# A change to a kernel

A Trainium2 kernel in Tile for eight cores. Each change is traced through the code before it is run; then its result is given, and at the end why.

## The inputs

From the reference program:

~~~python
kernel_name = 'mk_macaron_d2_jaxref_r8_4f1001'
~~~

The reference program's inputs, by name, type and shape, before any split over the cores:

~~~text
L0_attn_hidden_states: bfloat16 [4, 1024, 256]
L0_attn_Wq: bfloat16 [2048, 256]
L0_attn_bq: bfloat16 [2048]
L0_attn_Wk: bfloat16 [512, 256]
L0_attn_bk: bfloat16 [512]
L0_attn_Wv: bfloat16 [512, 256]
L0_attn_bv: bfloat16 [512]
L0_attn_Wo: bfloat16 [256, 2048]
L0_ffn_weight: bfloat16 [256, 256]
L0_ffn_bias: bfloat16 [256]
L1_attn_w_qkv: bfloat16 [256, 6144]
L1_attn_w_out: bfloat16 [2048, 256]
L1_ffn_Wr: bfloat16 [256, 1]
L1_ffn_br: bfloat16 [1]
L1_ffn_W1: bfloat16 [256, 1024]
L1_ffn_b1: bfloat16 [1024]
L1_ffn_W2: bfloat16 [1024, 256]
L1_ffn_b2: bfloat16 [256]
~~~

## The kernel

This version passes the check below.

~~~python
from concourse import mybir, bass
from concourse.kernels.custom_comms.operand import DstId, get_peer_info, remote_transfer
from concourse.libnrt import PhysicalAddress
from concourse.masks import make_identity
from concourse.replica_groups import logical_to_physical_core_id
F32 = mybir.dt.float32
BF = mybir.dt.bfloat16
HF = mybir.dt.float16
AF = mybir.ActivationFunctionType
OP = mybir.AluOpType
AX = mybir.AxisListType
MAGIC = 12582912.0
POOL = mybir.EngineType.Pool
SC = 1.0 / 128.0**0.5
LO_SUM, HI_SUM = 1e-25, 1e30
def input_shard_spec():
    return {
        "L0_attn_hidden_states": (("core_a", "core_b"), "hbm", None),
        "L1_attn_w_out": ("hbm", None),
    }
def kernel(tc, ins, outs):
    nc = tc.nc
    ins = {k: v.ap() for k, v in ins.items()}
    V, S, G, PE = nc.vector, nc.scalar, nc.gpsimd, nc.tensor
    with (
        tc.sbuf_pool(name="wp", bufs=1) as wp,
        tc.sbuf_pool(name="rot", bufs=2) as rot,
        tc.psum_pool(name="pm", bufs=4) as psM,
    ):
        bpc = tc.sbuf_pool(name="bp", bufs=1)
        bp = bpc.__enter__()
        pqc = tc.psum_pool(name="pq", bufs=4)
        psQ = pqc.__enter__()
        def mid(dt=F32):
            return psM.tile([128, 512 if dt == F32 else 1024], dt, name="mid")
        x_in = ins["L0_attn_hidden_states"].flatten().rearrange("(p j f) -> p j f", p=128, j=4)
        xin = wp.tile([128, 4, 256], BF, name="xin")
        nc.sync.dma_start(out=xin[:, 0:2], in_=x_in[:, 0:2])
        nc.scalar.dma_start(out=xin[:, 2:4], in_=x_in[:, 2:4])
        wfn = bp.tile([128, 2, 256], BF, name="wfn")
        nc.gpsimd.dma_start(out=wfn[:], in_=ins["L0_ffn_weight"].rearrange("(k p) d -> p k d", p=128))
        bfr = wp.tile([1, 256], BF, name="bfr")
        nc.scalar.dma_start(out=bfr[:], in_=ins["L0_ffn_bias"].unsqueeze(0))
        def load(pool, name, shape, src, tag=None):
            t = pool.tile(shape, BF, name=name, tag=tag or name)
            nc.sync.dma_start(out=t[:], in_=src)
            return t
        wkn = load(bp, "wkn", [128, 4, 256], ins["L0_attn_Wk"].rearrange("(k p) d -> p k d", p=128))
        wvn = load(bp, "wvn", [128, 4, 256], ins["L0_attn_Wv"].rearrange("(k p) d -> p k d", p=128))
        bkr = load(bp, "bkr", [128, 512], ins["L0_attn_bk"].unsqueeze(0).to_broadcast([128, 512]))
        bvr = load(bp, "bvr", [128, 512], ins["L0_attn_bv"].unsqueeze(0).to_broadcast([128, 512]))
        smalls = load(wp, "smalls", [16, 128], ins["L0_attn_bq"].rearrange("(k p) -> k p", p=128))
        wqn = load(bp, "wqn", [128, 16, 256], ins["L0_attn_Wq"].rearrange("(k p) d -> p k d", p=128), tag="t8b")
        won = load(bp, "won", [128, 2, 2048], ins["L0_attn_Wo"].rearrange("(k p) d -> p k d", p=128), tag="t8")
        smallb1 = load(wp, "smallb1", [8, 128], ins["L1_ffn_b1"].rearrange("(k p) -> k p", p=128))
        smallwr = load(wp, "smallwr", [2, 128], ins["L1_ffn_Wr"].rearrange("(k p) o -> k (p o)", p=128))
        brr = load(wp, "brr", [1, 1], ins["L1_ffn_br"].unsqueeze(0))
        b2r = load(wp, "b2r", [1, 256], ins["L1_ffn_b2"].unsqueeze(0))
        w1 = load(wp, "w1", [128, 2, 1024], ins["L1_ffn_W1"].rearrange("(k p) d -> p k d", p=128))
        w2 = load(wp, "w2", [128, 8, 256], ins["L1_ffn_W2"].rearrange("(k p) d -> p k d", p=128))
        wqkv = wp.tile([128, 2, 3, 1024], BF, name="wqkv")
        half = nc.sync.partition_id() % 2
        for k in range(2):
            for c in range(3):
                nc.sync.dma_start(
                    out=wqkv[:, k, c, :],
                    in_=ins["L1_attn_w_qkv"][k * 128 : (k + 1) * 128, bass.ds(half * 1024 + c * 2048, 1024)],
                )
        wout = load(wp, "wout", [128, 8, 256], ins["L1_attn_w_out"].rearrange("(k p) d -> p k d", p=128))
        idb = wp.tile([128, 128], BF, name="idb")
        make_identity(nc, idb[:])
        nhalf = wp.tile([128, 8], F32, name="nhalf")
        G.memset(nhalf[:], -0.5)
        idh = wp.tile([128, 128], HF, name="idh")
        G.tensor_copy(idh[:], idb[:])
        onesf = wp.tile([128, 128], F32, name="onesf")
        G.memset(onesf[:], 1.0)
        onesb = wp.tile([128, 128], BF, name="onesb")
        G.memset(onesb[:], 1.0)
        ones128 = wp.tile([128, 128], BF, name="ones128")
        G.memset(ones128[:], 1.0 / 128.0)
        warmr = wp.tile([128, 512], BF, name="warmr")
        G.memset(warmr[:], 0.5)
        phalf = wp.tile([128, 1], F32, name="phalf")
        G.memset(phalf[:], 0.5)
        econst = wp.tile([128, 4], F32, name="econst")
        G.memset(econst[:], 2.718281828459045)
        magic = wp.tile([128, 1], F32, name="magic")
        G.memset(magic[:], MAGIC)
        kvrecv = wp.tile([128, 516], F32, name="kvrecv")
        lcD = wp.tile([128, 2, 8], F32, name="lcD")
        lcF = wp.tile([128, 2, 8], F32, name="lcF")
        esD = wp.tile([128, 2], F32, name="esD")
        esF = wp.tile([128, 2], F32, name="esF")
        yTall = wp.tile([128, 2, 2, 512], HF, name="yTall")
        precv = wp.tile([128, 4, 256], F32, name="precv")
        ev = wp.tile([128, 4, 8, 256], BF, name="ev")
        def ln_stats(x, pre=None, post=None):
            st = rot.tile([128, 4, 6], F32, name="st")
            mv = rot.tile([128, 4, 2], F32, name="mv")
            ve = rot.tile([128, 4], F32, name="ve")
            rstd = rot.tile([128, 4], F32, name="rstd")
            def finish(j0):
                V.tensor_scalar(ve[:, j0 : j0 + 2].unsqueeze(2), mv[:, j0 : j0 + 2, 1:2], 1e-5, None, op0=OP.add)
                G.tensor_tensor(rstd[:, j0 : j0 + 2], ve[:, j0 : j0 + 2], nhalf[:, 0:2], op=OP.pow)
            with tc.manual_schedule(engines={mybir.EngineType.DVE}):
                if pre:
                    pre(0)
                    pre(1)
                V.bn_stats(st[:, 0, :], x[:, 0, :])
                V.bn_stats(st[:, 1, :], x[:, 1, :])
                if pre:
                    pre(2)
                else:
                    V.bn_stats(st[:, 2, :], x[:, 2, :])
                V.bn_aggr(mv[:, 0, :], st[:, 0, :])
                V.bn_aggr(mv[:, 1, :], st[:, 1, :])
                if pre:
                    pre(3)
                    finish(0)
                    V.bn_stats(st[:, 2, :], x[:, 2, :])
                else:
                    finish(0)
                V.bn_stats(st[:, 3, :], x[:, 3, :])
                V.bn_aggr(mv[:, 2, :], st[:, 2, :])
                V.bn_aggr(mv[:, 3, :], st[:, 3, :])
                finish(2)
                if post:
                    post(mv, rstd)
            return mv, rstd
        def warm(bank, n, after=None):
            w = bank()
            lhs = onesb[:, 0:1]
            if after is not None:
                lhs = rot.tile([128, 1], BF, name="tok", bufs=4)[:]
                V.tensor_copy(lhs, after)
            for _ in range(n):
                PE.matmul(w[0:1, 0:512], lhs, warmr[:], start=True, stop=True)
        def ln_T(x, yT, bank=None, n=0, pre=None, tile=None):
            y = rot.tile([128, 4, 256], HF, name="y")
            def post(mv, rstd):
                for j in range(4):
                    V.tensor_scalar(y[:, j, :], x[:, j, :], mv[:, j, 0:1], rstd[:, j : j + 1], op0=OP.subtract, op1=OP.mult)
            mv, rstd = ln_stats(x, pre, post)
            if n:
                warm(bank, n, x[:, 2, 0:1])
            for j in range(4):
                tp = tile() if tile else mid(HF)
                for k in range(2):
                    PE.transpose(tp[:, k * 128 : k * 128 + 128], y[:, j, k * 128 : k * 128 + 128], idh[:])
                S.copy(yT[:, :, j * 128 : j * 128 + 128], tp[:, 0:256].rearrange("p (k t) -> p k t", k=2))
                if n and j % 2:
                    warm(bank, 1 if j == 1 else 2)
            return mv, rstd
        def ffnq_front(x, hook=None, bank=None, wpost=None):
            nmean = rot.tile([128, 4], F32, name="nmean")
            def post(mv, rstd):
                V.tensor_scalar(nmean[:].unsqueeze(2), mv[:, :, 0:1], -1.0, None, op0=OP.mult)
                if wpost:
                    wpost()
            mv, rstd = ln_stats(x, post=post)
            if bank:
                warm(bank, 5, mv[:, 3, 0:1])
            xb = rot.tile([128, 4, 256], F32, name="xb", bufs=1)
            xc = rot.tile([128, 4, 256], F32, name="xc", bufs=1)
            am = rot.tile([128, 4], F32, name="am")
            xs = rot.tile([128, 4], F32, name="xs")
            qs = rot.tile([128, 4], F32, name="qs")
            xq = rot.tile([128, 4, 256], BF, name="xq", bufs=1)
            xqT = rot.tile([128, 4, 256], BF, name="xqT", bufs=1)
            for j0 in (0, 2):
                sl = slice(j0, j0 + 2)
                for j in (j0, j0 + 1):
                    S.activation(xc[:, j, :], x[:, j, :], AF.Identity, bias=nmean[:, j : j + 1])
            if hook:
                hook()
            for j0 in (0, 2):
                sl = slice(j0, j0 + 2)
                V.tensor_reduce(am[:, sl], xc[:, sl, :], axis=AX.X, op=OP.max, apply_absolute_value=True)
                V.tensor_tensor(am[:, sl], am[:, sl], rstd[:, sl], op=OP.mult)
                V.tensor_scalar(xs[:, sl], am[:, sl], 1.0 / 127.0, 1e-12, op0=OP.mult, op1=OP.max)
                V.reciprocal(qs[:, sl], xs[:, sl])
                V.tensor_tensor(qs[:, sl], qs[:, sl], rstd[:, sl], op=OP.mult)
                if bank:
                    warm(bank, 4 if j0 == 0 else 1, qs[:, j0 : j0 + 1])
                for j in (j0, j0 + 1):
                    S.activation(xc[:, j, :], xc[:, j, :], AF.Identity, scale=qs[:, j : j + 1], bias=magic[:])
                    V.tensor_scalar(xq[:, j, :], xc[:, j, :], MAGIC, 127.0, op0=OP.subtract, op1=OP.min)
                G.tensor_tensor(xb[:, sl], x[:, sl], bfb[:].unsqueeze(1).to_broadcast([128, 2, 256]), op=OP.add)
            for j in range(4):
                tp = mid(BF)
                for k in range(2):
                    PE.transpose(tp[:, k * 128 : k * 128 + 128], xq[:, j, k * 128 : k * 128 + 128], idb[:])
                S.copy(xqT[:, j, :], tp[:, 0:256])
            return xqT, xs, xb
        def ffnq_back(xqT, xs, xb):
            xn = rot.tile([128, 4, 256], F32, name="xn", bufs=3)
            for j in range(4):
                ap = mid()
                for i, (k, hl) in enumerate(((0, 0), (1, 0), (0, 1), (1, 1))):
                    PE.matmul(ap[:, 0:256], xqT[:, j, k * 128 : k * 128 + 128], wqT2[:, hl, k, :], start=i == 0, stop=i == 3)
                V.scalar_tensor_tensor(xn[:, j, :], ap[:, 0:256], xs[:, j : j + 1], xb[:, j, :], op0=OP.mult, op1=OP.add)
            return xn
        pe_order = tc.manual_schedule(engines={mybir.EngineType.PE, mybir.EngineType.Activation, POOL})
        pe_order.__enter__()
        bfb = wp.tile([128, 256], F32, name="bfb")
        def bias_half():
            tp = mid()
            PE.matmul(tp[:, 0:256], onesb[0:1, :], bfr[:], start=True, stop=True)
            S.activation(bfb[:], tp[:, 0:256], AF.Copy, scale=0.5)
        wkvT = bp.tile([128, 2, 1024], BF, name="wkvT")
        wqT = bp.tile([128, 2, 2048], BF, name="wqT")
        bq = wp.tile([128, 16], F32, name="bq")
        bq1 = wp.tile([128, 16], F32, name="bq1")
        def tr_kv(kd):
            tp = mid(BF)
            for i in range(8):
                src = wkn if i < 4 else wvn
                PE.transpose(tp[:, i * 128 : i * 128 + 128], src[:, i % 4, kd * 128 : kd * 128 + 128], idb[:])
            S.copy(wkvT[:, kd, :], tp[:])
        def tr_q(q, kd):
            tp = mid(BF)
            for i in range(8):
                PE.transpose(tp[:, i * 128 : i * 128 + 128], wqn[:, q * 8 + i, kd * 128 : kd * 128 + 128], idb[:])
            S.copy(wqT[:, kd, q * 1024 : q * 1024 + 1024], tp[:])
        wam = wp.tile([128, 2], F32, name="wam")
        wsc = wp.tile([128, 2], F32, name="wsc")
        winv = wp.tile([128, 2], F32, name="winv")
        wscH = wp.tile([128, 2], F32, name="wscH")
        wqf = bp.tile([128, 2, 256], F32, name="wqf")
        wqi = bp.tile([128, 2, 256], BF, name="wqi")
        whl = bp.tile([128, 2, 2, 256], BF, name="whl")
        wqT2 = wp.tile([128, 2, 2, 256], BF, name="wqT2")
        def quant_w():
            V.tensor_scalar(wsc[:], wam[:], 1e-8, 1.0 / 127.0, op0=OP.max, op1=OP.mult)
            V.reciprocal(winv[:], wsc[:])
            V.tensor_scalar(wscH[:], wsc[:], 0.5, None, op0=OP.mult)
            bias_half()
            for k in range(2):
                S.activation(wqf[:, k, :], wfn[:, k, :], AF.Identity, scale=winv[:, k : k + 1], bias=magic[:])
        frontA = ffnq_front(
            xin, quant_w, wpost=lambda: V.tensor_reduce(wam[:], wfn[:], axis=AX.X, op=OP.max, apply_absolute_value=True)
        )
        for k in range(2):
            V.tensor_scalar(wqi[:, k, :], wqf[:, k, :], MAGIC, 127.0, op0=OP.subtract, op1=OP.min)
            V.tensor_scalar(whl[:, 0, k, :], wqi[:, k, :], wscH[:, k : k + 1], None, op0=OP.mult)
            V.scalar_tensor_tensor(whl[:, 1, k, :], wqi[:, k, :], wscH[:, k : k + 1], whl[:, 0, k, :], op0=OP.mult, op1=OP.subtract)
        tp = mid(BF)
        for hl in range(2):
            for ko in range(2):
                for kd in range(2):
                    o = hl * 512 + kd * 256 + ko * 128
                    PE.transpose(tp[:, o : o + 128], whl[:, hl, ko, kd * 128 : kd * 128 + 128], idb[:])
        V.tensor_copy(wqT2[:].rearrange("p a b c -> p (a b c)"), tp[:])
        tr_kv(0)
        x = ffnq_back(*frontA)
        tr_kv(1)
        tr_q(0, 0)
        tr_q(0, 1)
        tr_q(1, 0)
        tr_q(1, 1)
        tp = mid(BF)
        PE.transpose(tp[:, 0:16], smalls[:], idb[0:16, 0:16])
        V.tensor_copy(bq[:], tp[:, 0:16])
        V.tensor_scalar(bq1[:], tp[:, 0:16], 1.0, None, op0=OP.add)
        woT = bp.tile([128, 16, 256], BF, name="woT", tag="t8b")
        def tr_o(q, evac):
            tp = mid(BF)
            for i in range(4):
                for ko in range(2):
                    h = q * 4 + i
                    PE.transpose(tp[:, i * 256 + ko * 128 : i * 256 + ko * 128 + 128], won[:, ko, h * 128 : h * 128 + 128], idb[:])
            evac(woT[:, q * 4 : q * 4 + 4, :].rearrange("p a b -> p (a b)"), tp[:])
        tr_o(0, S.copy)
        G.memset(ev[:].bitcast(F32), 0.0)
        rhl = bp.tile([128, 4, 128], BF, name="rhl")
        G.memset(rhl[:], 0.0)
        sel = bp.tile([128, 16, 128], BF, name="sel")
        sel0 = wp.tile([128, 16], BF, name="sel0")
        G.tensor_tensor(sel0[:], idb[:, 0:16], idb[:, 16:32], op=OP.add)
        G.tensor_copy(sel[:], sel0[:].unsqueeze(2).to_broadcast([128, 16, 128]))
        pe_order.__exit__(None, None, None)
        def prep_late():
            brb = wp.tile([128, 1], F32, name="brb")
            tp = mid()
            PE.matmul(tp[:, 0:1], onesb[0:1, :], brr[:], start=True, stop=True)
            S.copy(brb[:], tp[:, 0:1])
            b1 = wp.tile([128, 8], F32, name="b1")
            wrr = wp.tile([128, 2, 128], BF, name="wrr")
            tp = mid(BF)
            PE.transpose(tp[:, 16:24], smallb1[:], idb[0:8, 0:8])
            PE.transpose(tp[:, 24:26], smallwr[:], idb[0:2, 0:2])
            S.copy(b1[:], tp[:, 16:24])
            S.copy(wrr[:], tp[:, 24:26].unsqueeze(2).to_broadcast([128, 2, 128]))
            return brb, b1, wrr
        def prep_shift():
            ssq = wp.tile([128, 2, 2], F32, name="ssq")
            for c in range(2):
                for k in range(2):
                    junk = rot.tile([128, 1024], BF, name="e2")
                    S.activation(junk[:], wqkv[:, k, c, :], AF.Square, bias=zero1[:], accum_out=ssq[:, k, c : c + 1])
            tp = mid()
            for k in range(2):
                PE.matmul(tp[:, 0:2], onesf[:], ssq[:, k, :], start=k == 0, stop=k == 1)
            sst = wp.tile([128, 2], F32, name="sst")
            S.copy(sst[:], tp[:, 0:2])
            negc = wp.tile([128, 1], F32, name="negc")
            G.tensor_tensor(negc[:], sst[:, 0:1], sst[:, 1:2], op=OP.mult)
            G.tensor_tensor(negc[:], negc[:], phalf[:], op=OP.pow)
            G.tensor_scalar(negc[:], negc[:], -3.2 / 1024.0, 0.0, op0=OP.mult, op1=OP.add)
            return negc
        groups = [list(range(8))]
        with tc.collective(
            replica_groups=groups,
            shared_outs=[kvrecv[:], lcD[:], lcF[:], esD[:], esF[:], yTall[:], precv[:], ev[:]],
            sems=11,
        ) as cc:
            def p2p(k, dst, src):
                for arm in tc.SwitchCoreId([POOL], n=128):
                    r = arm.logical % 8
                    peer = PhysicalAddress.from_phys(logical_to_physical_core_id(arm.logical - r + (r ^ 1)))
                    info = get_peer_info(arm.pa, peer)
                    cc.remote_dma_fused(
                        [
                            remote_transfer(
                                dst_ids=[DstId(rid=peer.rid, pnc=peer.pnc)],
                                dma_engine_mask=info.peer_dma_mask,
                                remote_sem=cc.sems[k].sem,
                                src=src,
                                dst=dst,
                            )
                        ]
                    )
                cc.wait_inc(cc.sems[k], 16, acquire=[dst])
            pe_order = tc.manual_schedule(engines={mybir.EngineType.PE})
            pe_order.__enter__()
            yB = bp.tile([128, 2, 512], HF, name="yB")
            ln_T(x, yB)
            sk = bp.tile([128, 4, 512], BF, name="sk")
            vB = bp.tile([128, 4, 512], BF, name="vB")
            sq = bp.tile([128, 16, 512], BF, name="sq")
            def kv_proj(j):
                kp = mid()
                vp = mid()
                for o, pp in ((0, kp), (512, vp)):
                    for k in range(2):
                        PE.matmul(pp[:], yB[:, k, j * 128 : j * 128 + 128], wkvT[:, k, o : o + 512], start=k == 0, stop=k == 1 and o > 0)
                    if o == 0:
                        PE.matmul(pp[:], ones128[:], bkr[:], start=False, stop=True)
                e = rot.tile([128, 512], BF, name="e", bufs=4)
                S.activation(e[:], kp[:], AF.Exp)
                V.tensor_tensor(vB[:, j, :], vp[:], bvr[:], op=OP.add)
                V.tensor_scalar(e[:], e[:], 1.0, None, op0=OP.min)
                V.scalar_tensor_tensor(sk[:, j, :], kp[:], 0.0, e[:], op0=OP.max, op1=OP.add)
            def q_head(h):
                qp = psQ.tile([128, 512], F32, name="qp")
                for k in range(2):
                    PE.matmul(qp[:], wqT[:, k, h * 128 : h * 128 + 128], yB[:, k, :], start=k == 0, stop=k == 1)
                e = rot.tile([128, 512], BF, name="e", bufs=4)
                S.activation(e[:], qp[:], AF.Exp, bias=bq[:, h : h + 1])
                V.tensor_scalar(e[:], e[:], 1.0, None, op0=OP.min)
                V.scalar_tensor_tensor(sq[:, h, :], qp[:], bq1[:, h : h + 1], e[:], op0=OP.add, op1=OP.max)
            def q_pair(p):
                q_head(2 * p)
                q_head(2 * p + 1)
            def norm_half(c, fill):
                nT = mid()
                for j in range(4):
                    for i in range(8):
                        h = c * 8 + i
                        PE.matmul(nT[:, j * 8 + i : j * 8 + i + 1], sq[:, h, j * 128 : j * 128 + 128], ksc[:, h // 4 : h // 4 + 1], start=True, stop=True)
                nr = rot.tile([128, 4, 8], F32, name="nr")
                V.tensor_scalar(nr[:].rearrange("p a b -> p (a b)"), nT[:, 0:32], 1e-6, None, op0=OP.add)
                V.reciprocal(nr[:], nr[:])
                V.tensor_copy(rhl[:, :, c * 8 : c * 8 + 8], nr[:])
                V.tensor_tensor(rhl[:, :, 16 + c * 8 : 24 + c * 8], nr[:], rhl[:, :, c * 8 : c * 8 + 8], op=OP.subtract)
                fill()
                tp = mid(BF)
                for j in range(4):
                    PE.transpose(tp[:, j * 128 : j * 128 + 128], rhl[:, j, :], idb[:])
                rT = bp.tile([128, 512], BF, name="rT", bufs=2)
                V.tensor_copy(rT[:], tp[:, 0:512])
                return rT
            def m_pair(p):
                mp = mid()
                for hh in range(2):
                    h = 2 * p + hh
                    PE.matmul(mp[:, hh * 256 : hh * 256 + 256], kvT[:, h // 4, :], woT[:, h, :], start=True, stop=True)
                S.copy(M[:, 2 * p : 2 * p + 2, :].rearrange("p a b -> p (a b)"), mp[:])
            def scale_pair(p, rT):
                for h in (2 * p, 2 * p + 1):
                    rb = psQ.tile([128, 512], F32, name="qp")
                    PE.matmul(rb[:], sel[:, h, :], rT[:], start=True, stop=True)
                    V.tensor_tensor(sq[:, h, :], sq[:, h, :], rb[:], op=OP.mult)
            def out_pair(p):
                for i in range(2):
                    for j in range(4):
                        h = 2 * p + i
                        PE.matmul(
                            acc[j // 2][:, (j % 2) * 256 : (j % 2) * 256 + 256], sq[:, h, j * 128 : j * 128 + 128], M[:, h, :],
                            start=h == 0 and j % 2 == 0, stop=h == 15 and j % 2 == 1,
                        )
            for j in range(4):
                if j < 3:
                    tr_o(j + 1, S.copy)
                kv_proj(j)
            q_pair(0)
            q_pair(1)
            ksp = mid()
            for g in range(4):
                for j in range(4):
                    PE.matmul(ksp[:, g : g + 1], sk[:, j, g * 128 : g * 128 + 128], onesb[:, 0:1], start=j == 0, stop=j == 3)
            kvp = mid()
            for g in range(4):
                for j in range(4):
                    PE.matmul(
                        kvp[:, g * 128 : g * 128 + 128],
                        vB[:, j, g * 128 : g * 128 + 128],
                        sk[:, j, g * 128 : g * 128 + 128],
                        start=j == 0,
                        stop=j == 3,
                    )
            kvs = bp.tile([128, 516], F32, name="kvs")
            S.copy(kvs[:, 512:516], ksp[:, 0:4])
            S.copy(kvs[:, 0:512], kvp[:])
            p2p(0, kvrecv[:], kvs[:])
            q_pair(2)
            q_pair(3)
            kvT = bp.tile([128, 4, 128], BF, name="kvT")
            ksc = bp.tile([128, 4], BF, name="ksc")
            V.tensor_tensor(ksc[:], kvs[:, 512:516], kvrecv[:, 512:516], op=OP.add)
            V.tensor_tensor(kvT[:].rearrange("p a b -> p (a b)"), kvs[:, 0:512], kvrecv[:, 0:512], op=OP.add)
            M = bp.tile([128, 16, 256], BF, name="M", tag="t8")
            q_pair(4)
            rT = norm_half(0, lambda: (q_pair(5), [m_pair(p) for p in range(4)]))
            acc = [mid() for _ in range(2)]
            scale_pair(0, rT)
            q_pair(6)
            scale_pair(1, rT)
            q_pair(7)
            out_pair(0)
            scale_pair(2, rT)
            rT1 = norm_half(1, lambda: (scale_pair(3, rT), out_pair(1), [m_pair(p) for p in range(4, 8)], out_pair(2)))
            zero1 = wp.tile([128, 1], F32, name="zero1")
            V.tensor_scalar(zero1[:], rT1[:, 0:1], 0.0, None, op0=OP.mult)
            for p in range(4, 8):
                scale_pair(p, rT1)
                out_pair(p - 1)
            out_pair(7)
            brb, b1, wrr = prep_late()
            xB = rot.tile([128, 4, 256], F32, name="xn", bufs=3)
            for j in range(4):
                V.tensor_tensor(xB[:, j, :], x[:, j, :], acc[j // 2][:, (j % 2) * 256 : (j % 2) * 256 + 256], op=OP.add)
            x = xB
            def qbank():
                return psQ.tile([128, 512], F32, name="qp")
            warm(qbank, 6)
            x = ffnq_back(*ffnq_front(x, bank=qbank))
            pe_order.__exit__(None, None, None)
            negc = prep_shift()
            def moe(x, lcx, es, sem0, last, pool, pre=None):
                def bank():
                    return pool.tile([128, 512], F32, name="qp")
                gj = rot.tile([128, 1], F32, name="gj")
                S.activation(gj[:], (psend if last else x)[:, 0, 0:1], AF.Gelu)
                order = tc.manual_schedule(engines={mybir.EngineType.PE})
                order.__enter__()
                yT = rot.tile([128, 2, 512], HF, name="yT")
                acc = [mid() for _ in range(4)]
                for j in range(4):
                    PE.matmul(acc[j][:, 0:256], onesb[0:1, :], b2r[:], start=True, stop=False)
                mv, rstd = ln_T(x, yT, bank, 6, pre, lambda: pool.tile([128, 1024], HF, name="qp"))
                lp = bank()
                for k in range(2):
                    PE.matmul(lp[:], wrr[:, k, :], yT[:, k, :], start=k == 0, stop=k == 1)
                lcp = bank()
                for j in range(4):
                    for k in range(2):
                        PE.matmul(lcp[:, j : j + 1], yT[:, k, j * 128 : j * 128 + 128], wrr[:, k, 0:1], start=k == 0, stop=k == 1)
                lall = rot.tile([128, 512], F32, name="lall", bufs=1)
                S.activation(lall[:], lp[:], AF.Identity, bias=brb[:])
                lc = lcx[:, 0, 0:4]
                V.tensor_scalar(lc, lcp[:, 0:4], brb[:], None, op0=OP.add)
                V.reduce_max(lcx[:, 0, 4:5], lall[:], axis=AX.X)
                p2p(sem0, lcx[:, 1, 0:5], lcx[:, 0, 0:5])
                hT = rot.tile([128, 8, 512], BF, name="hT", bufs=1)
                def up(f):
                    hp = bank()
                    for k in range(2):
                        PE.matmul(hp[:], w1[:, k, f * 128 : f * 128 + 128], yT[:, k, :], start=k == 0, stop=k == 1)
                    S.activation(hT[:, f, :], hp[:], AF.Gelu, bias=b1[:, f : f + 1])
                def down(f):
                    for j in range(4):
                        PE.matmul(acc[j][:, 0:256], hT[:, f, j * 128 : j * 128 + 128], w2[:, f, :], start=False, stop=f == 7)
                def count(hf):
                    for i in range(4):
                        cm = rot.tile([128, 512], BF, name="cm", bufs=8)
                        V.tensor_scalar(cm[:], lall[:], lcx[:, hf, i : i + 1], None, op0=OP.is_lt)
                        for j in range(4):
                            PE.matmul(
                                cnt[:, j : j + 1], cm[:, j * 128 : j * 128 + 128], onesb[:, 0:1],
                                start=hf == 0 and i == 0 and j == 0, stop=hf == 1 and i == 3 and j == 3,
                            )
                up(0)
                up(1)
                up(2)
                down(0)
                up(3)
                cnt = bank()
                count(0)
                nmx = rot.tile([128, 1], F32, name="nmx")
                V.tensor_tensor(nmx[:], lcx[:, 0, 4:5], lcx[:, 1, 4:5], op=OP.max)
                e4 = rot.tile([128, 4], F32, name="e4")
                V.tensor_scalar(e4[:], lc, nmx[:], None, op0=OP.subtract)
                G.tensor_tensor(e4[:], econst[:], e4[:], op=OP.pow)
                down(1)
                up(4)
                down(2)
                count(1)
                up(5)
                down(3)
                up(6)
                down(4)
                em = rot.tile([128, 4], F32, name="em")
                V.scalar_tensor_tensor(em[:], cnt[:, 0:4], 127.5, e4[:], op0=OP.is_lt, op1=OP.mult)
                es1 = rot.tile([128, 1], F32, name="es1")
                V.reduce_sum(es1[:], em[:], axis=AX.X)
                dp = bank()
                PE.matmul(dp[:, 0:1], onesf[:], es1[:], start=True, stop=True)
                V.tensor_copy(es[:, 0:1], dp[:, 0:1])
                p2p(sem0 + 1, es[:, 1:2], es[:, 0:1])
                up(7)
                down(5)
                down(6)
                down(7)
                order.__exit__(None, None, None)
                ca = rot.tile([128, 4], F32, name="ca")
                cb = rot.tile([128, 4], F32, name="cb")
                V.tensor_scalar(ca[:], rstd[:], 0.5, None, op0=OP.mult)
                V.scalar_tensor_tensor(cb[:].unsqueeze(2), mv[:, :, 0:1], -1.0, ca[:].unsqueeze(2), op0=OP.mult, op1=OP.mult)
                V.tensor_scalar(ca[:], ca[:], 1.0, None, op0=OP.add)
                base = rot.tile([128, 4, 256], F32, name="base", bufs=1)
                for j in range(4):
                    V.tensor_scalar(base[:, j, :], x[:, j, :], ca[:, j : j + 1], cb[:, j : j + 1], op0=OP.mult, op1=OP.add)
                rd = rot.tile([128, 1], F32, name="rd")
                V.tensor_tensor(rd[:], es[:, 0:1], es[:, 1:2], op=OP.add)
                V.reciprocal(rd[:], rd[:])
                wt = rot.tile([128, 4], F32, name="wt")
                V.tensor_scalar(wt[:], em[:], rd[:], 0.5, op0=OP.mult, op1=OP.mult)
                if last:
                    xo = rot.tile([128, 4, 256], BF, name="xo", bufs=1)
                else:
                    xo = rot.tile([128, 4, 256], F32, name="xn", bufs=3)
                for j in range(4):
                    V.scalar_tensor_tensor(xo[:, j, :], acc[j][:, 0:256], wt[:, j : j + 1], base[:, j, :], op0=OP.mult, op1=OP.add)
                    if last:
                        for arm in tc.SwitchCoreId([POOL], n=128):
                            r = arm.logical % 8
                            root = PhysicalAddress.from_phys(logical_to_physical_core_id(arm.logical - r))
                            info = get_peer_info(arm.pa, root)
                            n = bin(info.peer_dma_mask).count("1")
                            cc.remote_dma_fused(
                                [
                                    remote_transfer(
                                        dst_ids=[DstId(rid=root.rid, pnc=root.pnc)],
                                        dma_engine_mask=info.peer_dma_mask,
                                        remote_sem=cc.sems[sem0 + 2 + j].sem,
                                        src=xo[:, j, :],
                                        dst=ev[:, j, r, :],
                                    )
                                ]
                            )
                            if r == 0:
                                tot = 0
                                for q in range(8):
                                    pq = PhysicalAddress.from_phys(logical_to_physical_core_id(arm.logical + q))
                                    tot += bin(get_peer_info(pq, root).peer_dma_mask).count("1")
                                cc.wait_inc(cc.sems[sem0 + 2 + j], tot, acquire=[ev[:, j]])
                        nc.sync.dma_start(
                            out=outs[0].ap().flatten().rearrange("(r p j f) -> j p r f", r=8, p=128, j=4)[j], in_=ev[:, j]
                        )
                return xo
            x = moe(x, lcD, esD, 1, False, psQ)
            bpc.__exit__(None, None, None)
            epc = tc.sbuf_pool(name="ep", bufs=1, reuse_waits="tile")
            ep = epc.__enter__()
            pqc.__exit__(None, None, None)
            psc = tc.psum_pool(name="ps", bufs=2)
            psS = psc.__enter__()
            def big():
                return psS.tile([128, 1024], F32, name="big")
            e_order = tc.manual_schedule(engines={mybir.EngineType.PE})
            e_order.__enter__()
            ln_T(x, yTall[:, 0], lambda: big()[:, 0:512], 7)
            p2p(3, yTall[:, 1], yTall[:, 0])
            vE = ep.tile([128, 8, 8, 129], BF, name="vE")
            V.memset(vE[:, :, :, 128:129].rearrange("p a b c -> p (a b) c"), 1.0)
            OT = ep.tile([128, 8, 1024], BF, name="OT")
            sums = ep.tile([128, 8, 8], F32, name="sums")
            psend = ep.tile([128, 4, 256], F32, name="psend")
            xE = rot.tile([128, 4, 256], F32, name="xn", bufs=3)
            def qk_tiles():
                qT = ep.tile([128, 1024], HF, name="qT", bufs=2)
                kT = ep.tile([128, 1024], HF, name="kT", bufs=2)
                return qT, kT
            def qk_piece(h, qk, c, hf):
                pp = mid()
                for k in range(2):
                    PE.matmul(pp[:], wqkv[:, k, c, h * 128 : h * 128 + 128], yTall[:, hf, k, :], start=k == 0, stop=k == 1)
                V.tensor_copy(qk[c][:, hf * 512 : hf * 512 + 512], pp[:])
            def v_piece(q, kt):
                pp = mid()
                for k in range(2):
                    PE.matmul(
                        pp[:], yTall[:, kt // 4, k, (kt % 4) * 128 : (kt % 4) * 128 + 128],
                        wqkv[:, k, 2, q * 512 : q * 512 + 512], start=k == 0, stop=k == 1,
                    )
                V.tensor_copy(vE[:, kt, q * 4 : q * 4 + 4, 0:128], pp[:].rearrange("p (a b) -> p a b", a=4))
            def score(qk, P, kt):
                qT, kT = qk
                sp = big()
                for hf in range(2):
                    PE.matmul(sp[:, hf * 512 : hf * 512 + 512], kT[:, kt * 128 : kt * 128 + 128], qT[:, hf * 512 : hf * 512 + 512], start=True, stop=True)
                S.activation(P[:, kt, :], sp[:], AF.Exp, bias=negc[:], scale=SC)
            QO = (4, 5, 6, 7, 0, 1, 2, 3)
            def av(h, P, op_, i, qt):
                for kt in range(8):
                    PE.matmul(op_[:, i * 129 : i * 129 + 129], P[:, kt, qt * 128 : qt * 128 + 128], vE[:, kt, h, :], start=kt == 0, stop=kt == 7)
            def normalise(h, op_, qt):
                ov = op_[:, 0:258].rearrange("p (a b) -> p a b", b=129)
                V.tensor_copy(sums[:, h, qt : qt + 2].unsqueeze(2), ov[:, :, 128:129])
                rs = rot.tile([128, 2], F32, name="rs")
                V.reciprocal(rs[:], sums[:, h, qt : qt + 2])
                on = rot.tile([128, 2, 128], BF, name="on", bufs=3)
                V.tensor_tensor(on[:], ov[:, :, 0:128], rs[:].unsqueeze(2).to_broadcast([128, 2, 128]), op=OP.mult)
                return on
            def transp(h, on, qt):
                tp = mid(BF)
                for i in range(2):
                    PE.transpose(tp[:, i * 128 : i * 128 + 128], on[:, i, :], idb[:])
                V.tensor_copy(OT[:, h, qt * 128 : qt * 128 + 256], tp[:, 0:256])
            def outproj(h0, h1, qt):
                op_ = mid()
                for h in range(h0, h1):
                    PE.matmul(op_[:, 0:256], OT[:, h, qt * 128 : qt * 128 + 128], wout[:, h, :], start=h == h0, stop=h == h1 - 1)
                return op_
            def part_out(qt):
                op_ = outproj(0, 7, qt)
                if qt < 4:
                    V.tensor_tensor(xE[:, qt, :], x[:, qt, :], op_[:, 0:256], op=OP.add)
                else:
                    S.copy(psend[:, qt - 4, :], op_[:, 0:256])
            def last_out(qt):
                op_ = outproj(7, 8, qt)
                dst = xE[:, qt, :] if qt < 4 else psend[:, qt - 4, :]
                V.tensor_tensor(dst, dst, op_[:, 0:256], op=OP.add)
            if True:
                qk = qk_tiles()
                for c in (1, 0):
                    qk_piece(0, qk, c, 0)
                for kt in range(4):
                    v_piece(0, kt)
                for c in (0, 1):
                    qk_piece(0, qk, c, 1)
                prev = None
                pend = []
                vq = [(1, kt) for kt in range(8)]
                for h in range(9):
                    if h < 8:
                        P = ep.tile([128, 8, 1024], BF, name="P", bufs=2)
                    nqk = qk_tiles() if h < 7 else None
                    for s in range(8):
                        if h < 8:
                            score(qk, P, s)
                        if h < 7 and s < 4:
                            qk_piece(h + 1, nqk, s // 2, s % 2)
                        if h == 0 and s >= 4:
                            v_piece(0, s)
                        if 1 <= h <= 4 and s in (4, 6):
                            v_piece(*vq.pop(0))
                        if h == 8:
                            part_out(QO[s])
                        if h > 0:
                            qt = QO[s]
                            if s % 2 == 0:
                                op_ = mid()
                            av(h - 1, prev, op_, s % 2, qt)
                            if len(pend) and s % 2 == 0:
                                transp(*pend.pop(0))
                            if s % 2 == 1:
                                pend.append((h - 1, normalise(h - 1, op_, qt - 1), qt - 1))
                            if h == 8 and s in (2, 4, 6) :
                                if s > 2:
                                    last_out(QO[s - 4])
                                    last_out(QO[s - 3])
                    qk = nqk
                    prev = P
                while pend:
                    p_ = pend.pop(0)
                    transp(*p_)
                chk = rot.tile([128, 64], F32, name="chk")
                cnt1 = rot.tile([128, 1], F32, name="cnt1")
                sf = sums[:].rearrange("p a b -> p (a b)")
                V.tensor_scalar(chk[:], sf, LO_SUM, None, op0=OP.is_ge)
                V.scalar_tensor_tensor(chk[:], sf, HI_SUM, chk[:], op0=OP.is_le, op1=OP.mult)
                V.reduce_sum(cnt1[:], chk[:], axis=AX.X)
                cp = mid()
                PE.matmul(cp[:, 0:1], onesf[:], cnt1[:], start=True, stop=True)
                bad = rot.tile([128, 1], mybir.dt.int32, name="bad")
                V.tensor_scalar(bad[:], cp[:, 0:1], -1.0, 8192.0, op0=OP.mult, op1=OP.add)
            e_order.__exit__(None, None, None)
            nbad = nc.values_load(bad[0:1, 0:1], min_val=0, max_val=8192)
            with tc.If(nbad > 0, preferred_fallthrough_block=False):
                with tc.For_i(0, 8, 1) as h:
                    qkf = qk_tiles()
                    for c in range(2):
                        for hf in range(2):
                            pp = mid()
                            for k in range(2):
                                PE.matmul(pp[:], wqkv[:, k, c, bass.ds(h * 128, 128)], yTall[:, hf, k, :], start=k == 0, stop=k == 1)
                            V.tensor_copy(qkf[c][:, hf * 512 : hf * 512 + 512], pp[:])
                    for qt in range(8):
                        sp = big()
                        for hf in range(2):
                            PE.matmul(sp[:, hf * 512 : hf * 512 + 512], qkf[0][:, qt * 128 : qt * 128 + 128], qkf[1][:, hf * 512 : hf * 512 + 512], start=True, stop=True)
                        mx = rot.tile([128, 1], F32, name="mx")
                        V.reduce_max(mx[:], sp[:], axis=AX.X)
                        V.tensor_scalar(mx[:], mx[:], -SC, None, op0=OP.mult)
                        sm = rot.tile([128, 1], F32, name="sm")
                        pf = rot.tile([128, 1024], BF, name="e2")
                        S.activation(pf[:], sp[:], AF.Exp, bias=mx[:], scale=SC, accum_out=sm[:])
                        V.reciprocal(sm[:], sm[:])
                        V.tensor_scalar(pf[:], pf[:], sm[:], None, op0=OP.mult)
                        tp = mid(BF)
                        for kt in range(8):
                            PE.transpose(tp[:, kt * 128 : kt * 128 + 128], pf[:, kt * 128 : kt * 128 + 128], idb[:])
                        pt = rot.tile([128, 1024], BF, name="e2")
                        S.copy(pt[:], tp[:])
                        of = mid()
                        for kt in range(8):
                            PE.matmul(of[:, 0:128], vE[:, kt, bass.ds(h, 1), 0:128].rearrange("p a b -> p (a b)"), pt[:, kt * 128 : kt * 128 + 128], start=kt == 0, stop=kt == 7)
                        V.tensor_copy(OT[:, bass.ds(h, 1), qt * 128 : qt * 128 + 128].rearrange("p a b -> p (a b)"), of[:, 0:128])
                for qt in range(8):
                    op_ = outproj(0, 7 if qt < 4 else 8, qt)
                    if qt < 4:
                        V.tensor_tensor(xE[:, qt, :], x[:, qt, :], op_[:, 0:256], op=OP.add)
                    else:
                        V.tensor_copy(psend[:, qt - 4, :], op_[:, 0:256])
            p2p(4, precv[:], psend[:])
            for s in range(4, 8):
                last_out(QO[s])
            psc.__exit__(None, None, None)
            pfc = tc.psum_pool(name="pf", bufs=4, reuse_waits="tile")
            moe(
                xE, lcF, esF, 5, True, pfc.__enter__(),
                lambda j: V.tensor_tensor(xE[:, j, :], xE[:, j, :], precv[:, j, :], op=OP.add),
            )
            pfc.__exit__(None, None, None)
            epc.__exit__(None, None, None)
~~~

## The check

Each version is built for the chip and then run in the instruction-level simulator with its race detector on. The run must end, and the outputs must be finite and agree with the reference within bounds. A version can fail by a data race, a semaphore race, a deadlock, NaN or inf, wrong values, a read of memory that it has not written, or a refusal by the build. The simulator fills memory that was never written with NaN and refuses most reads of bytes that still belong to an earlier tile. Tile gives a tile its slot at its first write; tiles of one tag take their slots in the order in which the code first writes them, while other ready work may be reordered; a deadlock over slots is found when the kernel is built. The race detector takes semaphore waits and drains, with what follows from them, as order. Queue order serves between TensorE's matmuls and transposes, except in the row-tile case below; on another engine it does not order a compute instruction's write after an earlier compute instruction's read, whatever the distance. It also counts as data races, when nothing orders them, two engines on one PSUM bank and 32-partition quadrant, reads included; two matmuls from different row tiles of one tiling mode into one bank and quadrant; and two Pool instructions in which different Q7 cores both read or both write the same 16 partitions, the cores being counted from each operand's start partition. A wait on an engine's compute instruction covers its earlier compute instructions. Most reads of SBUF or PSUM bytes last written under another tensor's name are refused, padding included.

## Change 1, to the kernel above

~~~diff
--- before.py
+++ after.py
@@ -708,6 +708,11 @@
                 PE.matmul(cp[:, 0:1], onesf[:], cnt1[:], start=True, stop=True)
                 bad = rot.tile([128, 1], mybir.dt.int32, name="bad")
                 V.tensor_scalar(bad[:], cp[:, 0:1], -1.0, 8192.0, op0=OP.mult, op1=OP.add)
+                own = big()
+                def own_last():
+                    for qt in range(4):
+                        PE.matmul(own[:, qt * 256 : qt * 256 + 256], OT[:, 7, qt * 128 : qt * 128 + 128], wout[:, 7, :], start=True, stop=True)
+                own_last()
             e_order.__exit__(None, None, None)
             nbad = nc.values_load(bad[0:1, 0:1], min_val=0, max_val=8192)
             with tc.If(nbad > 0, preferred_fallthrough_block=False):
@@ -746,9 +751,10 @@
                         V.tensor_tensor(xE[:, qt, :], x[:, qt, :], op_[:, 0:256], op=OP.add)
                     else:
                         V.tensor_copy(psend[:, qt - 4, :], op_[:, 0:256])
+                own_last()
             p2p(4, precv[:], psend[:])
-            for s in range(4, 8):
-                last_out(QO[s])
+            for qt in range(4):
+                V.tensor_tensor(xE[:, qt, :], xE[:, qt, :], own[:, qt * 256 : qt * 256 + 256], op=OP.add)
             psc.__exit__(None, None, None)
             pfc = tc.psum_pool(name="pf", bufs=4, reuse_waits="tile")
             moe(
~~~

### Trace

1. Hunks in order.
 - Hunk 1 adds `own = big()`, a [128,1024] F32 PSUM tile of tag "big" (4096 B, two banks, pool psS, bufs=2). It also defines `own_last()`, four single matmuls of head 7 for qt 0..3 into 256-column slices, and calls it inside `e_order`, after the `cp` matmul.
 - Hunk 2 calls `own_last()` again as the last line of the `If` body.
 - Hunk 3 replaces `last_out(QO[s])` for s 4..7 by four vector adds of `own` slices into xE[:, 0..3].

2. Arithmetic. QO = (4,5,6,7,0,1,2,3), so the removed loop served qt 0,1,2,3. Each call did `outproj(7, 8, qt)`, one matmul of OT[:, 7, qt*128...] by wout[:, 7, :] with start and stop, then an add into xE. The new matmul has the same operands, and the add `V.tensor_tensor(xE[:, qt, :], xE[:, qt, :], own[...])` is the same sum. The psend half, qt 4..7, is still finished at h=8, s=4 and s=6 by the untouched `last_out(QO[s - 4])` and `last_out(QO[s - 3])`. No head is dropped or doubled on the normal path.

3. Are the OT inputs complete? At h=8, s=5 appends qt 0 and s=7 appends qt 2. The pair for qt 0 is transposed at s=6, and `while pend` drains qt 2. These vector copies write OT[:, 7, 0:512] before `own_last()` in code, and the dependency tracking makes the PE reads wait for them. The manual order covers only PE; the transposes precede own's matmuls there, and the vector copies depend on nothing later on PE. That leaves no cycle.

4. Does sharing a bank between two starts lose data? qt=0 writes columns 0..255 and qt=1 columns 256..511, both in bank 0; qt=2 and qt=3 fill bank 1. The second start clears the written-bits of qt 0's columns. The Trainium skill's PSUM page states that such a start clears bits over the bank, not data, and nothing accumulates into `own` afterwards. All 1024 columns are written, each 256-column output stays within one bank, and the operands are BF by BF into F32. The values survive.

5. Fallback path. The loop rewrites OT for all heads. `outproj(0, 7 if qt < 4 else 8, qt)` gives xE heads 0..6 and psend all eight. Without a refresh, `own` would hold the rejected head 7. The added `own_last()` sits at the indent of `for qt in range(8)`, inside the If and after the For_i, so it recomputes from the new OT. The two writes of `own` are both PE with the same tile position, where queue order serves. Either branch leaves valid data for the adds.

6. Slots: `own` now lives across the If, and the loop body takes `sp = big()` eight times per trip. With two slots, own holds one, say A. The first sp takes B; it is read by `V.reduce_max` and the Exp activation, then released. Would the second sp insist on A? That would deadlock, since A's release follows the If. Allocation is from the free pool, not strict rotation. The kernel itself shows it: the two `acc` tiles hold two of four mid slots from `out_pair(0)` through `out_pair(7)`, while nT, four mp, a tp and the two `prep_late` tiles pass through the other two. So qt=1, qt=4 and qt=7 all reuse B, serially. The exp of one sp needs no later sp, so B always becomes free. At the first write of own, the score tiles of h=7 are all released by their exps.

7. Pool exit and reuse. The adds are coded before `psc.__exit__`. Pool pf takes the banks with `reuse_waits="tile"`, so its first writes into own's banks wait for the vector reads. Can this close a cycle? In moe the first pf tiles come from `warm(bank, 6, x[:, 2, 0:1])`, after `pre(j)`, which itself reads xE after the own adds. The adds need only own and xE, both produced earlier. No cycle forms, and PE does not enter a bank still being read.

8. Legality and races. Each add has one PSUM input and one SBUF input, with an SBUF output in place at identical addresses. VectorE reads own only after the tracked PE writes. psM's four banks and psS's four are separate and total eight. `p2p(4, ...)` touches psend and precv, not xE or own, and sem 4's count is unchanged. xE keeps its producers, `part_out` or the If body.

9. Weighing: the riskiest new access is `own` held over the loop's `sp = big()`. It closes because each sp is freed by `S.activation(pf[:], sp[:], ...)` and the free slot can be reused. Stale head 7 after the fallback closes on the inner `own_last()`. The forecast is a pass, with a small remainder for slot handling around the dynamic loop.

Verdict before the run: it passes the check (chance of passing: 88 in 100).

### Result

The version deadlocked.

~~~text
concourse.bass_interp.DeadlockException: Deadlock detected!
Tile big_3342 (needed by I-3312, BassTileLoopBlock from kernel.py::719) is waiting for a slot of tag 'big' (without tag= or offset=, a tile's tag is its name) of pool 'ps' (bufs=2); only 1 of that tag's slots is held (by big_3291), but this control-flow block can't start until as many are free as its body uses.
If the tiles on a line above must be live at the same time, raise bufs= for their tag or give some of them another tag.
Core 0 deadlocked waiting for tile slot big_3342 (space=PSUM, bytes=524288, tag=Some("big_ps_1699")) in instruction I-3312
Core 0, ins I-3599, InstMatmult from kernel.py::645 deadlocked waiting for instruction I-3373, InstTensorCopy from kernel.py::747 to complete in instruction I-3599
Core 0, ins I-3599, InstMatmult from kernel.py::645 deadlocked waiting for instruction I-3589, InstMatmult from kernel.py::746 to start in instruction I-3599
Core 0, ins I-3600, InstMatmult from kernel.py::645 deadlocked waiting for instruction I-3437, InstTensorCopy from kernel.py::747 to complete in instruction I-3600
Core 0,
~~~

## Trying a fix

The message says that `big_3342`, needed by loop block I-3312 at line 719 (`with tc.For_i(0, 8, 1) as h:`), waits although only one of the two 'big' slots is held, by `big_3291`. That is likely `own`: it is written before the `If` and read after it. Step 6 let the eight `sp = big()` share one free slot, but the block starts only when as many slots are free as its body uses, so two. `own` cannot be released first, because its adds follow the block. I-3599 and I-3600, matmuls of `outproj` (line 645), only wait behind lines 746 and 747 inside the loop. The set-off is `own = big()` outliving the branch. A repair can end that lifetime on each side; `mid` tiles would likewise span a body using `mid`. Allocating and adding inside `own_last()` serves both calls.

~~~diff
--- before.py
+++ after.py
@@ -709,8 +709,10 @@
                 bad = rot.tile([128, 1], mybir.dt.int32, name="bad")
                 V.tensor_scalar(bad[:], cp[:, 0:1], -1.0, 8192.0, op0=OP.mult, op1=OP.add)
-                own = big()
                 def own_last():
+                    own = big()
                     for qt in range(4):
                         PE.matmul(own[:, qt * 256 : qt * 256 + 256], OT[:, 7, qt * 128 : qt * 128 + 128], wout[:, 7, :], start=True, stop=True)
+                    for qt in range(4):
+                        V.tensor_tensor(xE[:, qt, :], xE[:, qt, :], own[:, qt * 256 : qt * 256 + 256], op=OP.add)
                 own_last()
             e_order.__exit__(None, None, None)
@@ -754,6 +756,4 @@
                 own_last()
             p2p(4, precv[:], psend[:])
-            for qt in range(4):
-                V.tensor_tensor(xE[:, qt, :], xE[:, qt, :], own[:, qt * 256 : qt * 256 + 256], op=OP.add)
             psc.__exit__(None, None, None)
             pfc = tc.psum_pool(name="pf", bufs=4, reuse_waits="tile")
~~~

Each `own` is now read out before the next block, so both 'big' slots are free when the loop starts. The fallback overwrites `xE` with heads 0 to 6 and its own call adds head 7 once, so no stale or doubled sum remains. PSUM stays at eight banks. The second `own` follows the loop through `OT`. The remaining risk is slot handling inside the `If` body or a fault hidden behind the deadlock; both look small. Chance of passing: 90 in 100.

The patched version passed the check.

The pass confirms that no slot of 'big' is held when the loop starts. The patch cures the fault for the check; it was not run on a chip. The matmuls stay ahead of the branch and packed in one tile. Given up is the placing of the four adds after `p2p(4, precv[:], psend[:])`, and the fallback overwrites their first result. The result does not show whether the fallback branch ran, so its own `own_last()` is not proven by values.

## Why change 1 failed

The deciding rule is printed in the message, for a block whose body does not use the tiles that already hold the tag's slots: such a control-flow block starts only when as many slots of the tag are free as its body uses, at most all of them. With `own` released only behind the loop, the block and the release waited for each other. Before the change no `big` tile was live across the `If`: every score tile had its last reader ahead of it, and head 7 of `xE` went through `mid` tiles first written after it.

On a chip. The build stops while the instructions are being ordered, so no program exists and nothing reaches a chip.

The trace in hindsight. Step 6 is the step that failed. It asked the right question, found that `own` holds one slot until after the `If`, and then closed it with "Allocation is from the free pool, not strict rotation" and "qt=1, qt=4 and qt=7 all reuse B, serially". That assumed that slots inside a dynamic loop are handed out one at a time, as in straight-line code.

The precedent offered, two `acc` tiles among four `mid` slots, runs through `out_pair` and `prep_late` with no such loop or `If` between, so it shows nothing about a loop. The printed code showed a `For_i` body with eight `big()` tiles over `bufs=2`, and a further `big` tile live on both sides of it. A body tag used more often than it has slots should have been counted as needing all of them.

Step 9 repeated the closure while naming slot handling around the dynamic loop as the remaining risk. The patched version keeps the operands and column slices of steps 2 and 4, and its pass bears them out on the path that the run took.

To carry over. When a change keeps a tile live across an `If` or `For_i` whose body does not use that tile, count the slots of its tag that the block's body uses and require them all to be free in addition to the held one. Straight-line reuse of a slot is no evidence for a control-flow block.
